# A change to a kernel

A Trainium2 kernel in raw Bass. Each change is traced through the code before it is run; then its result is given, and at the end why.

## The inputs

From the reference program:

~~~python
kernel_name = 'mk_gps_d2_gnn_r16_7c32ef'
~~~

The reference program's inputs, by name, type and shape:

~~~text
x: float32 [6250, 256]
src: int32 [100000]
dst: int32 [100000]
edge_weight: float32 [100000]
L0_gnn_weight: float32 [256, 256]
L0_gnn_bias: float32 [256]
L0_mix_Wq: float32 [256, 256]
L0_mix_bq: float32 [256]
L0_mix_Wk: float32 [256, 256]
L0_mix_bk: float32 [256]
L0_mix_Wv: float32 [256, 256]
L0_mix_bv: float32 [256]
L0_mix_Wo: float32 [256, 256]
L0_mix_bo: float32 [256]
L0_mix_W1: float32 [256, 1024]
L0_mix_b1: float32 [1024]
L0_mix_W2: float32 [1024, 256]
L0_mix_b2: float32 [256]
L0_mix_ln1_g: float32 [256]
L0_mix_ln1_b: float32 [256]
L0_mix_ln2_g: float32 [256]
L0_mix_ln2_b: float32 [256]
L0_ffn_gamma: float32 [256]
L0_ffn_beta: float32 [256]
L0_ffn_Wr: float32 [256, 8]
L0_ffn_br: float32 [8]
L0_ffn_W1: float32 [8, 256, 512]
L0_ffn_b1: float32 [8, 512]
L0_ffn_W2: float32 [8, 512, 256]
L0_ffn_b2: float32 [8, 256]
L1_gnn_W: float32 [256, 256]
L1_gnn_att_src: float32 [4, 64]
L1_gnn_att_dst: float32 [4, 64]
L1_gnn_bias: float32 [256]
L1_mix_w_qkv: float32 [768, 256, 5]
L1_mix_bn_gamma: float32 [768]
L1_mix_bn_beta: float32 [768]
L1_mix_w_dw: float32 [768, 1, 5]
L1_mix_w_pw: float32 [768, 32, 1]
L1_mix_w_res: float32 [256, 512, 1]
L1_mix_b_res: float32 [256]
L1_ffn_sW1: float32 [256, 256]
L1_ffn_sb1: float32 [256]
L1_ffn_sW2: float32 [256, 128]
L1_ffn_sb2: float32 [128]
L1_ffn_sW3: float32 [128, 256]
L1_ffn_sb3: float32 [256]
L1_ffn_eW1: float32 [4, 256, 128]
L1_ffn_eb1: float32 [4, 128]
L1_ffn_eW2: float32 [4, 128, 64]
L1_ffn_eb2: float32 [4, 64]
L1_ffn_eW3: float32 [4, 64, 256]
L1_ffn_eb3: float32 [4, 256]
L1_ffn_gW: float32 [256, 4]
L1_ffn_gb: float32 [4]
~~~

## The kernel

This version passes the check below. Parts that the changes do not touch are left out, as marked.

~~~python
import math
from contextlib import ExitStack
import numpy as np
import concourse.bass as bass
from concourse import mybir
F32 = mybir.dt.float32
I32 = mybir.dt.int32
U32 = mybir.dt.uint32
BF16 = mybir.dt.bfloat16
ALU = mybir.AluOpType
ACT = mybir.ActivationFunctionType
AX = mybir.AxisListType
P = 128
N = 6250
D = 256
T = (N + P - 1) // P
# ... lines 17 to 19 left out
STEPS = 18
# ... lines 21 to 27 left out
NEXP, HID = 8, 512
CQ = 768
TBL = D + 12
# ... lines 31 to 49 left out
def row(ap, parts=P):
# ... lines 51 to 81 left out
def over_pairs(eng, step, first=0, count=T):
# ... lines 83 to 87 left out
def build_edge_tables(nc, g):
    with ExitStack() as ctx:
# ... lines 90 to 104 left out
        turned = ctx.enter_context(nc.psum_tensor("et_turned", [P, 5, P], F32))
# ... lines 106 to 218 left out
def layer0_projections(nc, g):
    with ExitStack() as ctx:
        sb = lambda n, s, d=F32: ctx.enter_context(nc.sbuf_tensor(n, s, d))
        sem = lambda n: g.semaphore(nc, ctx, n)
        bank = lambda n: ctx.enter_context(nc.psum_tensor(n, [P, 512], F32))
# ... lines 224 to 234 left out
        turned, sum_ps = bank("a_turned"), bank("a_sumps")
# ... lines 236 to 248 left out
        def first(t):
# ... lines 250 to 278 left out
        def _(act):
            def copy_turned(t, b):
                act.wait_ge(s["x_turned"], t + 3)
                act.copy(xt[:, b, :, :], turned[:, 0:D].rearrange("p (c n) -> p c n", c=2)).then_inc(s["xt_ready"], 1)
            def step(t, b):
# ... lines 284 to 297 left out
                act.copy(sup[:, b, :], sup_ps[b][:, 0:D]).then_inc(s["sup_ready"], 1)
# ... lines 299 to 304 left out
        def _(dve):
            def norm(t, b):
# ... lines 307 to 354 left out
        def _(pe):
# ... lines 356 to 361 left out
            def sums(t, b):
# ... lines 363 to 390 left out
def layer0_edges_of_any_order(nc, g):
    with ExitStack() as ctx:
        sb = lambda n, s, d=F32: ctx.enter_context(nc.sbuf_tensor(n, s, d))
        sem = lambda n: g.semaphore(nc, ctx, n)
        sums = sb("ga_sums", [P, T, D])
# ... lines 396 to 404 left out
        def _(sp):
            general = sp.value_load(g.general[0:1, 0:1], min_val=0, max_val=1)
            with sp.If(general > 0):
                sp.dma_start(sums[:, :, :], g.x.rearrange("(t p) n -> p t n", p=P)).then_inc(x_in, 16)
# ... lines 409 to 414 left out
                sp.dma_start(g.x_plus.rearrange("(t p) n -> p t n", p=P), sums[:, :, :]).then_inc(stored, 16)
# ... lines 416 to 427 left out
        def _(dve):
            general = dve.value_load(g.general[0:1, 0:1], min_val=0, max_val=1)
            with dve.If(general > 0):
                dve.wait_ge(base_made, 1)
                dve.wait_ge(x_in, 16)
                with dve.Fori(0, EC) as c:
# ... lines 434 to 438 left out
                    with dve.Fori(0, T) as t:
# ... lines 440 to 442 left out
                        mine = sums[:, at, :].rearrange("p a n -> p (a n)")
# ... lines 444 to 456 left out
def layer1_edges_of_any_order(nc, g):
    with ExitStack() as ctx:
        sb = lambda n, s, d=F32: ctx.enter_context(nc.sbuf_tensor(n, s, d))
        sem = lambda n: g.semaphore(nc, ctx, n)
        rows = sb("gb_rows", [P, T, TBL])
        source, target, target_f = sb("gb_source", [P, 1], I32), sb("gb_target", [P, P], I32), sb("gb_targetf", [P, P])
        messages, ones, node_id = sb("gb_messages", [P, TBL]), sb("gb_ones", [P, P]), sb("gb_nodeid", [P, T])
        diagonal, scores = sb("gb_diagonal", [P, 4, P]), sb("gb_scores", [P, 4, P])
        penalty, alpha, turned = sb("gb_penalty", [P, P]), sb("gb_alpha", [P, 4, P]), sb("gb_turned", [P, 4, P])
        top, decay, part = sb("gb_top", [P, 4]), sb("gb_decay", [P, 4]), sb("gb_part", [P, 4])
        scores_ps, turned_ps, product = (ctx.enter_context(nc.psum_tensor("gb_ps" + n, [P, 512], F32)) for n in "abc")
        names = ("constants rows_in edges_in begun messages_in diagonal_ready scores_done alpha_ready exp_ready turned_done turned_ready "
                 "product_done edges_used stored").split()
# ... lines 470 to 472 left out
        def _(sp):
            general = sp.value_load(g.general[0:1, 0:1], min_val=0, max_val=1)
            with sp.If(general > 0):
                sp.dma_start(rows[:, :, :], g.att_table.rearrange("(t p) n -> p t n", p=P)).then_inc(s["rows_in"], 16)
# ... lines 477 to 481 left out
                sp.dma_start(g.att_table.rearrange("(t p) n -> p t n", p=P), rows[:, :, :]).then_inc(s["stored"], 16)
# ... lines 483 to 497 left out
        def _(act):
            general = act.value_load(g.general[0:1, 0:1], min_val=0, max_val=1)
            with act.If(general > 0):
                with act.Fori(0, EC) as c:
                    with act.Fori(0, T) as t:
# ... lines 503 to 506 left out
                        act.copy(turned[:, :, :], turned_ps[:, :].rearrange("p (h n) -> p h n", h=4)).then_inc(s["turned_ready"], 1)
        @block.vector
        def _(dve):
            general = dve.value_load(g.general[0:1, 0:1], min_val=0, max_val=1)
            with dve.If(general > 0):
                dve.wait_ge(s["constants"], 1)
                dve.wait_ge(s["rows_in"], 16)
                with dve.Fori(0, EC) as c:
# ... lines 515 to 517 left out
                    for h in range(4):
                        last = dve.tensor_scalar(diagonal[:, h, :], g.ident[:, :], messages[:, D + h:D + h + 1], None, ALU.mult)
                    last.then_inc(s["diagonal_ready"], 1)
                    dve.wait_ge(s["scores_done"], c + 1)
                    dve.tensor_copy(scores[:, :, :], scores_ps[:, :].rearrange("p (h n) -> p h n", h=4))
                    dve.drain()
                    with dve.Fori(0, T) as t:
                        at = bass.ds(t, 1)
                        mine = rows[:, at, 0:D].rearrange("p a (h n) -> p (a h) n", h=4)
                        highest = rows[:, at, D + 4:D + 8].rearrange("p a n -> p (a n)")
                        weight = rows[:, at, D + 8:D + 12].rearrange("p a n -> p (a n)")
                        dve.tensor_scalar(penalty[:, :], target_f[:, :], node_id[:, at], BIG, ALU.is_equal, ALU.mult)
                        for h in range(4):
                            dve.tensor_scalar(alpha[:, h, :], scores[:, h, :], g.a_dst[:, at, h:h + 1].rearrange("p a n -> p (a n)"), None, ALU.add)
# ... lines 532 to 537 left out
                        dve.tensor_reduce(top[:, :], alpha[:, :, :], AX.X, ALU.max)
# ... lines 539 to 547 left out
                        dve.reduce_sum(part[:, :], alpha[:, :, :], axis=AX.X)
                        dve.tensor_tensor(weight, weight, decay[:, :], ALU.mult)
                        dve.tensor_tensor(mine, mine, decay[:, :].unsqueeze(2).broadcast_to([P, 4, 64]), ALU.mult)
                        dve.drain()
                        dve.tensor_tensor(weight, weight, part[:, :], ALU.add)
# ... lines 553 to 557 left out
        def _(pe):
            general = pe.value_load(g.general[0:1, 0:1], min_val=0, max_val=1)
            with pe.If(general > 0):
                pe.wait_ge(s["constants"], 1)
                with pe.Fori(0, EC) as c:
                    pe.wait_ge(s["diagonal_ready"], c + 1)
                    pe.matmul(scores_ps[:, :], ones[:, :], diagonal[:, :, :].rearrange("p h n -> p (h n)"), start=True, stop=True).then_inc(s["scores_done"], 1)
                    with pe.Fori(0, T) as t:
                        pe.wait_ge(s["exp_ready"], c * T + t + 1)
                        for h in range(4):
                            last = pe.transpose(turned_ps[:, h * P:(h + 1) * P], alpha[:, h, :], g.ident[:, :])
                        last.then_inc(s["turned_done"], 1)
                        pe.wait_ge(s["turned_ready"], c * T + t + 1)
                        for h in range(4):
                            last = pe.matmul(product[:, h * 64:(h + 1) * 64], turned[:, h, :], messages[:, h * 64:(h + 1) * 64], start=True, stop=True)
                        last.then_inc(s["product_done"], 1)
def layer0_graph_and_attention(nc, g):
    with ExitStack() as ctx:
        sb = lambda n, s, d=F32: ctx.enter_context(nc.sbuf_tensor(n, s, d))
        sem = lambda n: g.semaphore(nc, ctx, n)
        bank = lambda n: ctx.enter_context(nc.psum_tensor(n, [P, 512], F32))
# ... lines 579 to 594 left out
        names = ("weights gathers_begun sources_ready spread_ready spread_free messages_free x_free attn_done ratio_ready out_done h1_ready "
                 "turned_done h1t_ready up_done hidden_ready down_done down_used agg_done agg_copied x1_ready").split()
# ... lines 597 to 633 left out
        def _(act):
            def copy_sums(t, b):
                act.wait_ge(s["agg_done"], t + 1)
                act.wait_ge(s["x1_ready"], t)
                act.copy(gathered[:, b, :], agg_ps[:, 0:D]).then_inc(s["agg_copied"], 1)
            def step(t, b, first):
                copy_sums(t, b)
                act.wait_ge(s["turned_done"], t + 1)
                act.copy(h1_t[:, :, :], turned_ps[:, 0:D].rearrange("p (c n) -> p c n", c=2)).then_inc(s["h1t_ready"], 1)
# ... lines 643 to 650 left out
        def _(dve):
# ... lines 652 to 695 left out
            def step(t, b, first, final=False):
# ... lines 697 to 702 left out
                if not first:
# ... lines 704 to 717 left out
        def _(pe):
            def sums(t, b, half):
# ... lines 720 to 729 left out
            def step(t, b, first):
# ... lines 731 to 738 left out
                sums(t, b, 0).then_inc(s["spread_free"], 1)
# ... lines 740 to 744 left out
                sums(t, b, 1).then_inc(s["agg_done"], 1)
# ... lines 746 to 748 left out
                if not first:
# ... lines 750 to 752 left out
                for c in range(2):
                    last = pe.transpose(turned_ps[:, c * P:(c + 1) * P], h1[:, b, c * P:(c + 1) * P], g.ident[:, :])
                last.then_inc(s["turned_done"], 1)
                pe.wait_ge(s["h1t_ready"], t + 1)
                if not first:
# ... lines 758 to 766 left out
def layer0_experts(nc, g):
    with ExitStack() as ctx:
        sb = lambda n, s, d=F32: ctx.enter_context(nc.sbuf_tensor(n, s, d))
        sem = lambda n: g.semaphore(nc, ctx, n)
        bank = lambda n: ctx.enter_context(nc.psum_tensor(n, [P, 512], F32))
# ... lines 772 to 784 left out
        weight = sb("d_weight", [P, 2, NEXP])
        second = sb("d_second", [P, NEXP])
        weight_t = sb("d_weightt", [NEXP, P])
# ... lines 788 to 791 left out
        names = ("weights xe_ready turned_done xet_ready routed gap_ready ratio_ready weight_ready weight_turned "
                 "weightt_ready bias_done bias_used up_done hidden_ready down_done down_used").split()
# ... lines 794 to 812 left out
        def _(act):
            def copy_turned(t, b):
                act.wait_ge(s["turned_done"], t + 1)
                act.copy(xe_t[:, b, :, :], turned_ps[:, 0:D].rearrange("p (c n) -> p c n", c=2)).then_inc(s["xet_ready"], 1)
# ... lines 817 to 819 left out
            def copy_weights(t, b):
                act.wait_ge(s["weight_turned"], t + 1)
                act.copy(weight_t[:, :], weight_ps[0:NEXP, 0:P]).then_inc(s["weightt_ready"], 1)
# ... lines 823 to 841 left out
        def _(dve):
            def rows(t):
                return g.xn[:, bass.ds(t, 1), :].rearrange("p a n -> p (a n)")
            def first_norm(t, b):
                normalise(dve, work[:, :], rows(t), stats[:, :], mv[:, :], rs[:, :], tmp[:, :])
# ... lines 847 to 864 left out
            def weigh(t, b):
# ... lines 866 to 872 left out
                dve.tensor_scalar(weight[:, b, :], g.node[:, 0:NEXP], best_f[:, 0:1], share[:, 0:1], ALU.is_equal, ALU.mult)
                dve.tensor_scalar(second[:, :], g.node[:, 0:NEXP], best_f[:, 1:2], share[:, 1:2], ALU.is_equal, ALU.mult)
                dve.drain()
                dve.tensor_tensor(weight[:, b, :], weight[:, b, :], second[:, :], ALU.add).then_inc(s["weight_ready"], 1)
            def add_expert(t, b, e):
                dve.wait_ge(s["down_done"], t * NEXP + e + 1)
                dve.scalar_tensor_tensor(rows(t), down_ps[e % 2][:, 0:D], weight[:, b, e:e + 1], rows(t), ALU.mult, ALU.add).then_inc(s["down_used"], 1)
                dve.drain()
            def step(t, b, final):
                dve.wait_ge(s["bias_done"], t + 1)
                dve.tensor_tensor(rows(t), rows(t), bias_ps[:, 0:D], ALU.add).then_inc(s["bias_used"], 1)
# ... lines 884 to 902 left out
        def _(pe):
            def turn(t, b):
                pe.wait_ge(s["xe_ready"], t + 1)
                for c in range(2):
                    last = pe.transpose(turned_ps[:, c * P:(c + 1) * P], xe[:, b, c * P:(c + 1) * P], g.ident[:, :])
# ... lines 908 to 913 left out
            def turn_weights(t, b):
                pe.wait_ge(s["weight_ready"], t + 1)
                pe.transpose(weight_ps[0:NEXP, 0:P], weight[:, b, :], g.ident[:, :]).then_inc(s["weight_turned"], 1)
            def biases(t, b):
                pe.wait_ge(s["weightt_ready"], t + 1)
                pe.wait_ge(s["bias_used"], t)
                pe.matmul(bias_ps[:, 0:D], weight_t[:, :], b_2[:, :], start=True, stop=True).then_inc(s["bias_done"], 1)
# ... lines 921 to 951 left out
def layer1_projections(nc, g):
    with ExitStack() as ctx:
        sb = lambda n, s, d=F32: ctx.enter_context(nc.sbuf_tensor(n, s, d))
        sem = lambda n: g.semaphore(nc, ctx, n)
        bank = lambda n: ctx.enter_context(nc.psum_tensor(n, [P, 512], F32))
# ... lines 957 to 970 left out
        names = ("weights valid_made clipped_ready logs_ready pair_ready turned_done pairt_ready projected dst_taken "
                 "table_ready conv_ready stats_taken").split()
# ... lines 973 to 999 left out
        def _(act):
# ... lines 1001 to 1003 left out
            def step(t, b):
                act.wait_ge(s["turned_done"], t + 1)
                act.copy(pair_t[:, b, :, :], turned_ps[:, :].rearrange("p (c n) -> p c n", c=4)).then_inc(s["pairt_ready"], 1)
                act.wait_ge(s["projected"], t + 1)
                act.wait_ge(s["dst_taken"], t + 1)
                act.copy(table[:, b, 0:D + 4], att_ps[:, 0:D + 4]).then_inc(s["table_ready"], 1)
                act.wait_ge(conv_out[b], uses_before(t, b))
                act.wait_ge(s["stats_taken"], t)
                act.copy(conv[:, b, 0:4, :], conv_ps0[:, :].rearrange("p (c n) -> p c n", c=4))
                act.copy(conv[:, b, 4:6, :], conv_ps1[:, 0:2 * P].rearrange("p (c n) -> p c n", c=2)).then_inc(s["conv_ready"], 1)
            over_pairs(act, step)
        @block.vector
        def _(dve):
# ... lines 1017 to 1069 left out
            for c in range(2):
# ... lines 1071 to 1073 left out
                dve.reduce_sum(w_att[:, c, D:D + 8].rearrange("p (k h) -> p k h", k=2), folded[:, :, :, :], axis=AX.X)
                dve.drain()
            def rows(t, b):
# ... lines 1077 to 1081 left out
            def step(t, b, final=False):
                if not final:
                    rows(t + 1, 1 - b)
# ... lines 1085 to 1098 left out
            rows(0, 0)
# ... lines 1100 to 1104 left out
        def _(pe):
            pe.wait_ge(s["weights"], LOADS)
            def step(t, b):
                pe.wait_ge(s["pair_ready"], t + 1)
                pe.wait_ge(s["pairt_ready"], t)
                for k in range(2):
                    for c in range(2):
                        last = pe.transpose(turned_ps[:, (k * 2 + c) * P:(k * 2 + c + 1) * P], pair[:, b, k, c * P:(c + 1) * P], g.ident[:, :])
# ... lines 1113 to 1123 left out
def split_bf16(dve, parts, x, rest):
    dve.tensor_copy(parts[0], x)
    dve.drain()
    dve.tensor_tensor(rest, x, parts[0], ALU.subtract)
    dve.drain()
    dve.tensor_copy(parts[1], rest)
    dve.drain()
    dve.tensor_tensor(rest, rest, parts[1], ALU.subtract)
    dve.drain()
    dve.tensor_copy(parts[2], rest)
def layer1_outputs(nc, g):
    with ExitStack() as ctx:
        sb = lambda n, s, d=F32: ctx.enter_context(nc.sbuf_tensor(n, s, d))
        sem = lambda n: g.semaphore(nc, ctx, n)
        bank = lambda n, d=F32: ctx.enter_context(nc.psum_tensor(n, [P, 2048 // (4 if d == F32 else 2)], d))
# ... lines 1139 to 1144 left out
        score, first = sb("e_score", [P, STEPS, 4]), sb("e_first4", [P, STEPS, 4])
# ... lines 1146 to 1157 left out
        gat_neg, gat = sb("e_gatneg", [P, D]), sb("e_gat", [P, 2, D])
# ... lines 1159 to 1169 left out
        xf, xf_t = sb("e_xf", [P, D]), sb("e_xft", [P, 2, P])
        stats, mv, rs = sb("e_stats", [P, 6]), sb("e_mv", [P, 2]), sb("e_rs", [P, 1])
        s_w1, s_w2, s_w3 = sb("e_sw1", [P, 2, D]), sb("e_sw2", [P, 2, P]), sb("e_sw3", [P, D])
        x_w1, x_w2, x_w3 = sb("e_xw1", [P, 4, 2, P]), sb("e_xw2", [P, 4, 64]), sb("e_xw3", [64, 4, D])
        s_b1, s_b2, x_b1, x_b2 = sb("e_sb1", [P, 2]), sb("e_sb2", [P, 1]), sb("e_xb1", [P, 4]), sb("e_xb2", [64, 4])
        out_b = sb("e_outb", [5, D])
        g_w, g_b = sb("e_gw", [P, 2, 4]), sb("e_gb", [P, 4])
        hid_s, hid_x, hid_s2, hid_x2 = sb("e_hids", [P, 2, P]), sb("e_hidx", [P, 4, P]), sb("e_hids2", [P, P]), sb("e_hidx2", [64, 4, P])
        gate, gate_e, gate_m, gate_s = sb("e_gate", [P, 8]), sb("e_gatee", [P, 4]), sb("e_gatem", [P, 1]), sb("e_gates", [P, 1])
        top, best, best_f, gap, ratio, share = sb("e_top", [P, 8]), sb("e_best", [P, 8], U32), sb("e_bestf", [P, 8]), sb("e_gap", [P, 1]), sb("e_ratio", [P, 1]), sb("e_share", [P, 2])
        weight, second, weight_t = sb("e_weightx", [P, 5]), sb("e_second", [P, 4]), sb("e_weightt", [5, P])
        result = sb("e_result", [P, 2, D])
        st_ps = [bank("e_st0", BF16), bank("e_st1", BF16)]
        sc_ps, agg_ps, m_ps, f_ps = bank("e_sc"), bank("e_aggps"), [bank("e_m0"), bank("e_m1")], [bank("e_f0"), bank("e_f1")]
        names = ("weights identh sources_ready gathers_begun messages_free own_free spread_ready spreadh_ready scores_ready turned_rows rows_ready "
                 "run_ready run_turned st_done st_copied runh_ready picked_done picked_ready nodeh_ready fetched_done fetched_ready "
                 "z_ready ex_ready scaled agg_done gat_neg gat_exp "
# ... lines 1187 to 1193 stand in the diff
        conv_loaded = [sem("e_conv_in0"), sem("e_conv_in1")]
# ... lines 1195 to 1203 stand in the diff
                    parts[chain][part]()
        def turns(eng, turn):
            turn(-1, 1, True, False, False)
            turn(0, 0, True, True, False)
# ... lines 1208 to 1214 left out
        def _(sp):
# ... lines 1216 to 1223 left out
            load(x_w3[:, :, :], g.w["L1_ffn_eW3"].rearrange("e p n -> p e n"))
            load(out_b[0:4, :], g.w["L1_ffn_eb3"])
            load(out_b[4:5, :], row(g.w["L1_ffn_sb3"], 1))
# ... lines 1227 to 1242 left out
            def store(t, b):
                sp.wait_ge(s["result_ready"], t + 1)
# ... lines 1245 to 1262 left out
        def _(pool):
# ... lines 1264 to 1266 left out
            pool.tensor_copy(ident_h[:, :], g.ident[:, :]).then_inc(s["identh"], 1)
# ... lines 1268 to 1282 left out
            def X(t, b):
                def cut(out, norm):
                    inverse_root(r1[:, :], norm, 1e-30, ALU.max)
                    return pool.tensor_scalar(out, r1[:, :], ATANH_MAX, 1.0, ALU.mult, ALU.min)
                def scale_1():
                    pool.wait_ge(s["norm2_ready"], t + 1)
                    cut(scale1[:, :], norm2[:, :]).then_inc(s["scale1_ready"], 1)
                def scale_3():
                    pool.wait_ge(s["norm3_ready"], t + 1)
                    pool.wait_ge(s["ft_ready"], t)
                    cut(scale3[:, :], norm3[:, :]).then_inc(s["scale3_ready"], 1)
                def length():
                    pool.wait_ge(s["norm4_ready"], t + 1)
                    inverse_root(r4[:, :], norm4[:, :], 1e-30, ALU.max)
                    pool.tensor_tensor(length4[:, :], root_in[:, :], r4[:, :], ALU.mult).then_inc(s["length_ready"], 1)
                return {"scale_1": scale_1, "scale_3": scale_3, "length": length}
            def F(t, b):
                def root():
                    pool.wait_ge(s["moments_ready"], t + 1)
                    inverse_root(rs[:, :], mv[:, 1:2], EPS, ALU.add)
                    pool.sem_inc(s["rs_ready"], 1)
                return {"root": root}
            def G(t, b):
# ... lines 1306 to 1312 stand in the diff
                gather(0, 0, part)
            turns(pool, turn)
        @block.scalar
        def _(act):
            def G(t, b):
                def halves():
                    act.wait_ge(s["agg_done"], t)
                    act.wait_ge(s["spread_ready"], t + 1)
                    act.copy(spread_h[:, :, :], spread[:, :, :]).then_inc(s["spreadh_ready"], 1)
                def rows_():
                    act.wait_ge(s["turned_rows"], t + 1)
                    act.copy(rows_t[:, :], sc_ps[0:S4, 0:2 * P]).then_inc(s["rows_ready"], 1)
                def turned():
                    for r in range(3):
                        act.wait_ge(s["st_done"], t * 3 + r + 1)
                        act.copy(spread_t[:, r * 6:r * 6 + 6, :], st_ps[r % 2][:, 0:6 * P].rearrange("p (j n) -> p j n", j=6)).then_inc(s["st_copied"], 1)
                def picks():
                    act.wait_ge(s["picked_done"], t + 1)
                    act.copy(picked[:, :, :], sc_ps[:, 0:STEPS * 13].rearrange("p (j n) -> p j n", j=STEPS)).then_inc(s["picked_ready"], 1)
                def fetches():
                    act.wait_ge(s["fetched_done"], t + 1)
                    act.copy(fetched[:, :, :], sc_ps[:, 0:STEPS * 24].rearrange("p (j n) -> p j n", j=STEPS)).then_inc(s["fetched_ready"], 1)
                def exps():
                    act.wait_ge(s["z_ready"], t + 1)
                    act.activation(ex[:, b, :], z[:, :], ACT.Exp).then_inc(s["ex_ready"], 1)
                def elu():
                    act.wait_ge(s["gat_neg"], t + 1)
                    act.activation(gat_neg[:, :], gat_neg[:, :], ACT.Exp).then_inc(s["gat_exp"], 1)
                return {"halves": halves, "rows": rows_, "turned": turned, "picks": picks, "fetches": fetches, "exps": exps, "elu": elu}
            def X(t, b):
                def relu():
                    act.wait_ge(conv_loaded[b], uses_before(t, b))
                    for c in range(6):
                        last = act.activation(conv_in[:, b, c, :], conv_in[:, b, c, :], ACT.Relu, bias=bn_b[:, c:c + 1], scale=bn_a[:, c:c + 1])
                    last.then_inc(s["h_in"], 1)
                def copies():
                    flat = cat[:, :, :].rearrange("p a n -> p (a n)")
                    act.wait_ge(s["mixed_ready"], t)
                    for r in range(2):
                        act.wait_ge(s["m_done"], t * 2 + r + 1)
                        act.copy(flat[:, r * 384:r * 384 + 384], m_ps[0][:, 0:384])
                        act.copy(flat[:, CQ + r * 384:CQ + r * 384 + 384], m_ps[1][:, 0:384]).then_inc(s["m_copied"], 1)
                    act.drain()
                    act.activation(squares[:, :], flat, ACT.Square, accum_out=norm2[:, :]).then_inc(s["norm2_ready"], 1)
                def scale():
                    act.wait_ge(s["scale1_ready"], t + 1)
                    act.activation(cat[:, :, 0:64], cat[:, :, 0:64], ACT.Relu, scale=scale1[:, :])
                    act.activation(cat[:, :, 64:96], cat[:, :, 64:96], ACT.Copy, scale=scale1[:, :]).then_inc(s["scaled_cat"], 1)
                def square3():
                    act.wait_ge(s["mixed_ready"], t + 1)
                    act.activation(squares[:, 0:512], mixed[:, :, :].rearrange("p a n -> p (a n)"), ACT.Square, accum_out=norm3[:, :]).then_inc(s["norm3_ready"], 1)
                def turned():
                    act.wait_ge(s["mixed_turned"], t + 1)
                    act.copy(mixed_t[:, :, :], f_ps[0][:, :].rearrange("p (c n) -> p c n", c=4)).then_inc(s["mixedt_ready"], 1)
                def square4():
                    act.drain()
                    act.wait_ge(s["ft_ready"], t + 1)
                    act.activation(squares[:, 0:D], ft[:, :], ACT.Square, accum_out=norm4[:, :]).then_inc(s["norm4_ready"], 1)
                def tanh():
                    act.wait_ge(s["length_ready"], t + 1)
                    act.activation(tanh4[:, :], length4[:, :], ACT.Tanh).then_inc(s["tanh_ready"], 1)
                return {"relu": relu, "copies": copies, "scale": scale, "square3": square3, "turned": turned, "square4": square4, "tanh": tanh}
# ... lines 1375 to 1381 stand in the diff
                        act.activation(hid_s[:, c, :], f_ps[1][:, c * P:(c + 1) * P], ACT.Relu, bias=s_b1[:, c:c + 1])
                    for e in range(4):
                        last = act.activation(hid_x[:, e, :], f_ps[0][:, e * P:(e + 1) * P], ACT.Relu, bias=x_b1[:, e:e + 1])
                    last.then_inc(s["hidden1_ready"], 1)
                def gates():
                    act.wait_ge(s["gate_max"], t + 1)
                    act.activation(gate_e[:, :], gate[:, 0:4], ACT.Exp, bias=gate_m[:, :], accum_out=gate_s[:, :]).then_inc(s["gate_exp"], 1)
                def layer_2():
                    act.wait_ge(s["hidden2"], t + 1)
                    act.activation(hid_s2[:, :], f_ps[1][:, 0:P], ACT.Relu, bias=s_b2[:, :])
                    for e in range(4):
                        last = act.activation(hid_x2[:, e, :], f_ps[0][0:64, e * P:(e + 1) * P], ACT.Relu, bias=x_b2[:, e:e + 1])
                    last.then_inc(s["hidden2_ready"], 1)
                def ratios():
                    act.wait_ge(s["gap_ready"], t + 1)
                    act.activation(ratio[:, :], gap[:, :], ACT.Exp).then_inc(s["ratio_ready"], 1)
                def weights():
# ... lines 1399 to 1406 stand in the diff
                one_turn(ORDER, (G, X, F), t, b, on)
            turns(act, turn)
        @block.vector
        def _(dve):
            def rows(t):
# ... lines 1412 to 1416 left out
            def G(t, b):
                at = bass.ds(t * STEPS, STEPS)
                def build():
                    dve.wait_ge(s["agg_done"], t)
                    dve.wait_ge(s["spreadh_ready"], t)
# ... lines 1422 to 1424 left out
                    dve.tensor_copy(first[:, :, :], wide(g.e_first[:, at], 4)).then_inc(s["scores_ready"], 1)
                def scan():
                    dve.wait_ge(s["rows_ready"], t + 1)
                    dve.tensor_tensor_scan(run[:, :], rows_t[:, P:2 * P], rows_t[:, 0:P], -BIG, ALU.add, ALU.max).then_inc(s["run_ready"], 1)
                def last_of_run():
# ... lines 1430 to 1436 left out
                def node_max():
# ... lines 1438 to 1445 left out
                    dve.tensor_reduce(top_src[:, :], picked_sum[:, :, :].rearrange("p j h -> p h j"), AX.X, ALU.max)
# ... lines 1447 to 1461 left out
                def exponents():
# ... lines 1463 to 1474 left out
                def scale():
# ... lines 1476 to 1482 left out
                def finish():
# ... lines 1484 to 1497 left out
                    dve.tensor_scalar(gat_neg[:, :], agg[:, :], 0.0, None, ALU.min).then_inc(s["gat_neg"], 1)
                    dve.sem_inc(s["own_free"], 1)
                def elu():
                    dve.wait_ge(s["gat_exp"], t + 1)
                    dve.scalar_tensor_tensor(gat[:, b, :], agg[:, :], 0.0, gat_neg[:, :], ALU.max, ALU.add)
# ... lines 1503 to 1505 left out
                return {"build": build, "scan": scan, "last_of_run": last_of_run, "node_max": node_max, "exponents": exponents, "scale": scale, "finish": finish, "elu": elu}
            def X(t, b):
                def attend():
                    dve.wait_ge(s["scaled_cat"], t + 1)
                    dve.wait_ge(s["mixedt_ready"], t)
                    dve.wait_ge(s["norm3_ready"], t)
                    q, k, v = cat[:, :, 0:32], cat[:, :, 32:64], cat[:, :, 64:96]
                    dve.tensor_scalar(divisor[:, :, :], v, 1e-15, None, ALU.add)
                    dve.reduce_sum(k_sum[:, :], k, axis=AX.X)
                    dve.drain()
                    dve.reciprocal(divisor[:, :, :], divisor[:, :, :])
                    dve.tensor_tensor(mixed[:, :, :], v, wide(k_sum[:, :], 32), ALU.mult)
                    dve.drain()
                    dve.tensor_tensor(mixed[:, :, :], mixed[:, :, :], q, ALU.mult)
                    dve.drain()
                    dve.tensor_tensor(mixed[:, :, :], mixed[:, :, :], divisor[:, :, :], ALU.mult).then_inc(s["mixed_ready"], 1)
                def tangent():
                    dve.wait_ge(s["res_done"], t + 1)
                    dve.wait_ge(s["scale3_ready"], t + 1)
                    dve.scalar_tensor_tensor(ft[:, :], f_ps[1][:, 0:D], scale3[:, :], b_res[:, :], ALU.mult, ALU.add).then_inc(s["ft_ready"], 1)
                def sum_up():
                    dve.wait_ge(s["tanh_ready"], t + 1)
                    dve.scalar_tensor_tensor(radius4[:, :], tanh4[:, :], MAXNORM, r4[:, :], ALU.min, ALU.mult)
                    dve.tensor_tensor(gat[:, b, :], gat[:, b, :], rows(t), ALU.add)
                    dve.drain()
                    dve.scalar_tensor_tensor(rows(t), ft[:, :], radius4[:, :], gat[:, b, :], ALU.mult, ALU.add)
                    dve.drain()
                    dve.sem_inc(s["x3_ready"], 1)
                return {"attend": attend, "tangent": tangent, "sum_up": sum_up}
            def F(t, b):
                def moments():
                    dve.bn_stats(stats[:, :], rows(t))
                    dve.drain()
                    dve.bn_aggr(mv[:, :], stats[:, :]).then_inc(s["moments_ready"], 1)
                def norm():
                    dve.wait_ge(s["rs_ready"], t + 1)
                    dve.wait_ge(s["xf_turned"], t)
                    dve.tensor_scalar(xf[:, :], rows(t), mv[:, 0:1], rs[:, :], ALU.subtract, ALU.mult)
                    dve.drain()
                    dve.sem_inc(s["xf_ready"], 1)
                def gate_1():
# ... lines 1547 to 1549 left out
                    dve.tensor_reduce(gate_m[:, :], gate[:, 0:4], AX.X, ALU.max)
                    dve.drain()
                    dve.tensor_scalar(gate_m[:, :], gate_m[:, :], -1.0, None, ALU.mult).then_inc(s["gate_max"], 1)
                def gate_2():
# ... lines 1554 to 1564 left out
                def gate_3():
# ... lines 1566 to 1569 left out
                    dve.drain()
                    dve.tensor_tensor(share[:, 1:2], share[:, 0:1], ratio[:, :], ALU.mult)
                    dve.drain()
                    dve.tensor_scalar(weight[:, 0:4], g.node[:, 0:4], best_f[:, 0:1], share[:, 0:1], ALU.is_equal, ALU.mult)
                    dve.tensor_scalar(second[:, :], g.node[:, 0:4], best_f[:, 1:2], share[:, 1:2], ALU.is_equal, ALU.mult)
# ... lines 1575 to 1596 stand in the diff
            dve.memset(weight[:, 4:5], 1.0)
            dve.sem_inc(s["messages_free"], 2)
            dve.wait_ge(s["weights"], LOADS)
            for c in range(6):
                dve.bn_aggr(bn_mv[:, c, :], g.conv_stats[:, c, :, :].rearrange("p a n -> p (a n)"))
# ... lines 1602 to 1622 left out
        def _(pe):
            def G(t, b):
                def scores():
                    pe.wait_ge(s["scores_ready"], t + 1)
                    pe.wait_ge(s["fetched_ready"], t)
                    pe.transpose(sc_ps[0:S4, 0:P], score[:, :, :].rearrange("p j h -> p (j h)"), g.ident[:, :])
                    pe.transpose(sc_ps[0:S4, P:2 * P], first[:, :, :].rearrange("p j h -> p (j h)"), g.ident[:, :]).then_inc(s["turned_rows"], 1)
                def turn_spread():
                    pe.wait_ge(s["spreadh_ready"], t + 1)
                    for r in range(3):
                        if r == 0:
                            pe.wait_ge(s["st_copied"], t * 3)
                        if r == 2:
                            pe.wait_ge(s["st_copied"], t * 3 + 1)
                        for j in range(6):
                            last = pe.transpose(st_ps[r % 2][:, j * P:(j + 1) * P], spread_h[:, r * 6 + j, :], ident_h[:, :])
                        last.then_inc(s["st_done"], 1)
                def turn_run():
                    pe.wait_ge(s["run_ready"], t + 1)
                    pe.transpose(sc_ps[:, 2 * P:2 * P + S4], run[:, :], g.ident[0:S4, 0:S4]).then_inc(s["run_turned"], 1)
                def pick():
                    pe.wait_ge(s["runh_ready"], t + 1)
                    for j in range(STEPS):
                        last = pe.matmul(sc_ps[:, j * 13:(j + 1) * 13], spread_h[:, j, :], run_h[:, j, :], start=True, stop=True)
                    last.then_inc(s["picked_done"], 1)
                def fetch():
                    pe.wait_ge(s["nodeh_ready"], t + 1)
                    pe.wait_ge(s["st_copied"], t * 3 + 3)
                    for j in range(STEPS):
                        last = pe.matmul(sc_ps[:, j * 24:(j + 1) * 24], spread_t[:, j, :], node_h[:, :, :].rearrange("p k n -> p (k n)"), start=True, stop=True)
                    last.then_inc(s["fetched_done"], 1)
                def sums():
                    for half in range(2):
                        pe.wait_ge(s["scaled"], t * 2 + half + 1)
                        if half == 0:
                            pe.wait_ge(s["gat_neg"], t)
                        for j in range(half * HALF, half * HALF + HALF):
                            last = pe.matmul(agg_ps[:, 0:D + 4], spread[:, j, :], messages[:, b, j, 0:D + 4], start=j == 0, stop=j == STEPS - 1)
                    last.then_inc(s["agg_done"], 1)
                    pe.wait_ge(s["agg_done"], t + 1)
                    pe.sem_inc(s["messages_free"], 1)
                return {"scores": scores, "turn_spread": turn_spread, "turn_run": turn_run, "pick": pick, "fetch": fetch, "sums": sums}
# ... lines 1665 to 1670 stand in the diff
                            pe.transpose(m_ps[0][:, c * P:(c + 1) * P], conv_in[:, b, r * 3 + c, :], g.ident[:, :])
                        for c in range(3):
                            last = pe.matmul(m_ps[1][:, c * P:(c + 1) * P], conv_in[:, b, r * 3 + c, :], w_pw[:, r * 3 + c, :], start=True, stop=True)
                        last.then_inc(s["m_done"], 1)
                    pe.wait_ge(s["m_done"], t * 2 + 2)
# ... lines 1676 to 1682 stand in the diff
                def residual():
                    pe.wait_ge(s["mixedt_ready"], t + 1)
                    for c in range(4):
                        last = pe.matmul(f_ps[1][:, 0:D], mixed_t[:, c, :], w_res[:, c, :], start=c == 0, stop=c == 3)
# ... lines 1687 to 1702 stand in the diff
                        for c in range(2):
                            pe.matmul(f_ps[1][:, o * P:(o + 1) * P], s_w1[:, c, o * P:(o + 1) * P], xf_t[:, c, :], start=c == 0, stop=c == 1)
                    for e in range(4):
                        for c in range(2):
                            last = pe.matmul(f_ps[0][:, e * P:(e + 1) * P], x_w1[:, e, c, :], xf_t[:, c, :], start=c == 0, stop=c == 1)
                    last.then_inc(s["hidden1"], 1)
                def layer_2():
                    pe.wait_ge(s["hidden1_ready"], t + 1)
                    for c in range(2):
                        pe.matmul(f_ps[1][:, 0:P], s_w2[:, c, :], hid_s[:, c, :], start=c == 0, stop=c == 1)
                    for e in range(4):
# ... lines 1714 to 1734 stand in the diff
            turns(pe, turn)
WEIGHTS = ['L0_gnn_weight', 'L0_gnn_bias', 'L0_mix_Wq', 'L0_mix_bq', 'L0_mix_Wk', 'L0_mix_bk', 'L0_mix_Wv', 'L0_mix_bv',
           'L0_mix_Wo', 'L0_mix_bo', 'L0_mix_W1', 'L0_mix_b1', 'L0_mix_W2', 'L0_mix_b2', 'L0_mix_ln1_g', 'L0_mix_ln1_b',
           'L0_mix_ln2_g', 'L0_mix_ln2_b', 'L0_ffn_gamma', 'L0_ffn_beta', 'L0_ffn_Wr', 'L0_ffn_br', 'L0_ffn_W1',
# ... lines 1739 to 1743 left out
def build(nc, g, stages=99):
    with ExitStack() as ctx:
        sb = lambda n, s, d=F32: ctx.enter_context(nc.sbuf_tensor(n, s, d))
        g.ident = sb("ident", [P, P])
# ... lines 1748 to 1752 left out
        g.e_dst, g.e_weight, g.e_last, g.e_first = (sb("e_" + n, [P, T * STEPS]) for n in ("dst", "weight", "last", "first"))
# ... lines 1754 to 1794 left out
    arrays.update(x=x, src=src, dst=dst, ew=ew)
# ... lines 1796 to 1799 left out
def kernel(**inputs):
# ... lines 1801 to 1806 left out
    build(nc, g)
# ... lines 1808 to 1810 left out
~~~

## The check

Each version is built for the chip and then run in the instruction-level simulator with its race detector on. The run must end, and the outputs must be finite and agree with the reference within bounds. A version can fail by a data race, a semaphore race, a deadlock, NaN or inf, wrong values, a read of memory that it has not written, or a refusal by the build. The simulator fills memory that was never written with NaN and refuses most reads of bytes that still belong to an earlier tile. The race detector takes semaphore waits and drains, with what follows from them, as order. Queue order serves between TensorE's matmuls and transposes, except in the row-tile case below; on another engine it does not order a compute instruction's write after an earlier compute instruction's read, whatever the distance. It also counts as data races, when nothing orders them, two engines on one PSUM bank and 32-partition quadrant, reads included; two matmuls from different row tiles of one tiling mode into one bank and quadrant; and two Pool instructions in which different Q7 cores both read or both write the same 16 partitions, the cores being counted from each operand's start partition. A wait on an engine's compute instruction covers its earlier compute instructions. Most reads of SBUF or PSUM bytes last written under another tensor's name are refused, padding included.

## Change 1, to the kernel above

~~~diff
--- before.py
+++ after.py
@@ -1187,7 +1187,7 @@
                  "bn_ready h_in lifted m_done m_copied norm2_ready scale1_ready scaled_cat mixed_ready norm3_ready mixed_turned mixedt_ready res_done "
                  "ft_ready norm4_ready length_ready tanh_ready x3_ready "
                  "roots_begun scale3_ready moments_ready rs_ready xf_ready xf_turned xft_ready hidden1 hidden1_ready hidden2 hidden2_ready gate_max gate_exp gap_ready ratio_ready weight_ready weight_turned weightt_ready "
-                 "shared_done expert_done expert_used result_ready").split()
+                 "expert_done expert_used result_ready").split()
         s = {n: sem("e_" + n) for n in names}
         messages_in = [sem("e_messages_in0"), sem("e_messages_in1")]
         own_in = [sem("e_own_in0"), sem("e_own_in1")]
@@ -1195,9 +1195,11 @@
         result_out = [sem("e_result_out0"), sem("e_result_out1")]
         LOADS = 16 * 28
         block = ctx.enter_context(nc.Block())
+        def expert_ps(e):
+            return (f_ps[0], m_ps[0])[e // 2][:, e % 2 * D:(e % 2 + 1) * D]
         def one_turn(order, chains, t, b, on):
             G, X, F = chains
-            parts = {"G": G(t + 1, 1 - b) if on[0] else {}, "X": X(t, b) if on[1] else {}, "F": F(t - 1, 1 - b) if on[2] else {}}
+            parts = {"G": G(t + 1, 1 - b) if on[0] else {}, "Y": X(t + 1, 1 - b) if on[0] else {}, "X": X(t, b) if on[1] else {}, "F": F(t - 1, 1 - b) if on[2] else {}}
             for name in order:
                 chain, part = name.split(".")
                 if part in parts[chain]:
@@ -1306,7 +1308,7 @@
                 if isinstance(t, int) and t >= T - 1:
                     return {}
                 return {"first": lambda: gather(t + 1, 1 - b, 0), "second": lambda: gather(t + 1, 1 - b, 1), "third": lambda: gather(t + 1, 1 - b, 2)}
-            ORDER = "F.root G.first X.scale_1 G.second X.scale_3 G.third X.length".split()
+            ORDER = "F.root G.first X.scale_3 G.second X.length G.third Y.scale_1".split()
             def turn(t, b, *on):
                 one_turn(ORDER, (G, X, F), t, b, on)
             for part in range(3):
@@ -1375,7 +1377,7 @@
             def F(t, b):
                 def turned():
                     act.wait_ge(s["xf_turned"], t + 1)
-                    act.copy(xf_t[:, :, :], f_ps[0][:, 0:D].rearrange("p (c n) -> p c n", c=2)).then_inc(s["xft_ready"], 1)
+                    act.copy(xf_t[:, :, :], m_ps[0][:, 0:D].rearrange("p (c n) -> p c n", c=2)).then_inc(s["xft_ready"], 1)
                 def layer_1():
                     act.wait_ge(s["hidden1"], t + 1)
                     for c in range(2):
@@ -1399,8 +1401,8 @@
                     act.wait_ge(s["weight_turned"], t + 1)
                     act.copy(weight_t[:, :], m_ps[0][0:5, 0:P]).then_inc(s["weightt_ready"], 1)
                 return {"turned": turned, "layer_1": layer_1, "gates": gates, "layer_2": layer_2, "ratios": ratios, "weights": weights}
-            ORDER = ("G.halves G.rows F.turned X.relu X.copies G.turned F.layer_1 F.gates X.scale G.picks F.layer_2 F.ratios X.square3 "
-                     "G.fetches F.weights X.turned G.exps X.square4 X.tanh G.elu").split()
+            ORDER = ("G.rows F.turned G.halves X.square3 X.turned G.turned G.picks F.layer_1 X.square4 X.tanh Y.relu F.gates G.fetches "
+                     "F.layer_2 F.ratios G.exps F.weights Y.copies Y.scale G.elu").split()
             act.wait_ge(s["weights"], LOADS)
             act.wait_ge(s["bn_ready"], 1)
             def turn(t, b, *on):
@@ -1575,22 +1577,19 @@
                     dve.drain()
                     dve.tensor_tensor(weight[:, 0:4], weight[:, 0:4], second[:, :], ALU.add).then_inc(s["weight_ready"], 1)
                 def outputs():
-                    dve.wait_ge(s["shared_done"], t + 1)
+                    dve.wait_ge(s["expert_done"], t + 1)
                     dve.wait_ge(result_out[b], uses_before(t, b))
                     res = result[:, b, :]
                     dve.tensor_tensor(res, rows(t), f_ps[1][:, 0:D], ALU.add)
-                    for e, ps_ in enumerate((f_ps[0], m_ps[0], m_ps[1], f_ps[0])):
+                    for e in range(4):
                         dve.drain()
-                        dve.wait_ge(s["expert_done"], t * 4 + e + 1)
-                        last = dve.scalar_tensor_tensor(res, ps_[:, 0:D], weight[:, e:e + 1], res, ALU.mult, ALU.add)
-                        if e < 3:
-                            last.then_inc(s["expert_used"], 1)
+                        dve.scalar_tensor_tensor(res, expert_ps(e), weight[:, e:e + 1], res, ALU.mult, ALU.add)
                     dve.drain()
                     dve.sem_inc(s["expert_used"], 1)
                     dve.sem_inc(s["result_ready"], 1)
                 return {"moments": moments, "norm": norm, "gate_1": gate_1, "gate_2": gate_2, "gate_3": gate_3, "outputs": outputs}
-            ORDER = ("F.moments G.build F.norm G.scan G.last_of_run F.gate_1 G.node_max X.attend F.gate_2 G.exponents F.gate_3 "
-                     "F.outputs G.scale X.tangent G.finish X.sum_up G.elu").split()
+            ORDER = ("F.moments G.build F.norm G.scan X.attend G.last_of_run G.node_max X.tangent F.gate_1 G.exponents F.gate_2 F.gate_3 "
+                     "G.scale F.outputs X.sum_up G.finish G.elu").split()
             def turn(t, b, *on):
                 one_turn(ORDER, (G, X, F), t, b, on)
             dve.memset(gate[:, :], -1.0)
@@ -1665,6 +1664,8 @@
             def X(t, b):
                 def lift():
                     pe.wait_ge(s["h_in"], t + 1)
+                    if not (isinstance(t, int) and t < 1):
+                        pe.wait_ge(s["expert_used"], t - 1)
                     for r in range(2):
                         pe.wait_ge(s["m_copied"], t * 2 + r)
                         for c in range(3):
@@ -1676,7 +1677,8 @@
                     pe.sem_inc(s["lifted"], 1)
                 def turn_mixed():
                     pe.wait_ge(s["mixed_ready"], t + 1)
-                    pe.wait_ge(s["expert_used"], t * 4)
+                    if not (isinstance(t, int) and t < 1):
+                        pe.wait_ge(s["expert_used"], t - 1)
                     for c in range(4):
                         last = pe.transpose(f_ps[0][:, c * P:(c + 1) * P], mixed[:, c * 4:c * 4 + 4, :].rearrange("p a n -> p (a n)"), g.ident[:, :])
                     last.then_inc(s["mixed_turned"], 1)
@@ -1687,16 +1689,19 @@
                     last.then_inc(s["res_done"], 1)
                 return {"lift": lift, "turn_mixed": turn_mixed, "residual": residual}
             def F(t, b):
+                def of_next(value, most):
+                    return min(value, most) if isinstance(t, int) else value
                 def turned():
                     pe.wait_ge(s["xf_ready"], t + 1)
-                    pe.wait_ge(s["mixedt_ready"], t + 1)
+                    pe.wait_ge(s["m_copied"], of_next(2 * t + 4, 2 * T))
                     for c in range(2):
-                        last = pe.transpose(f_ps[0][:, c * P:(c + 1) * P], xf[:, c * P:(c + 1) * P], g.ident[:, :])
+                        last = pe.transpose(m_ps[0][:, c * P:(c + 1) * P], xf[:, c * P:(c + 1) * P], g.ident[:, :])
                     last.then_inc(s["xf_turned"], 1)
                 def layer_1():
                     pe.wait_ge(s["xft_ready"], t + 1)
-                    pe.wait_ge(s["ft_ready"], t + 1)
-                    pe.wait_ge(s["gat_neg"], T if isinstance(t, int) and t == T - 1 else t + 2)
+                    pe.wait_ge(s["mixedt_ready"], of_next(t + 2, T))
+                    pe.wait_ge(s["ft_ready"], of_next(t + 2, T))
+                    pe.wait_ge(s["gat_neg"], of_next(t + 2, T))
                     for c in range(2):
                         pe.matmul(agg_ps[:, 264:268], xf_t[:, c, :], g_w[:, c, :], start=c == 0, stop=c == 1)
                     for o in range(2):
@@ -1714,21 +1719,19 @@
                         last = pe.matmul(f_ps[0][0:64, e * P:(e + 1) * P], x_w2[:, e, :], hid_x[:, e, :], start=True, stop=True)
                     last.then_inc(s["hidden2"], 1)
                 def weights():
-                    pe.wait_ge(s["m_copied"], 2 * T if isinstance(t, int) and t == T - 1 else t * 2 + 4)
                     pe.wait_ge(s["weight_ready"], t + 1)
                     pe.transpose(m_ps[0][0:5, 0:P], weight[:, :], g.ident[:, :]).then_inc(s["weight_turned"], 1)
                 def outputs():
                     pe.wait_ge(s["hidden2_ready"], t + 1)
                     pe.wait_ge(s["weightt_ready"], t + 1)
                     pe.matmul(f_ps[1][:, 0:D], hid_s2[:, :], s_w3[:, :], start=True, stop=False)
-                    pe.matmul(f_ps[1][:, 0:D], weight_t[:, :], out_b[:, :], start=False, stop=True).then_inc(s["shared_done"], 1)
-                    for e, ps_ in enumerate((f_ps[0], m_ps[0], m_ps[1], f_ps[0])):
-                        if e == 3:
-                            pe.wait_ge(s["expert_used"], t * 4 + 1)
-                        pe.matmul(ps_[:, 0:D], hid_x2[:, e, :], x_w3[:, e, :], start=True, stop=True).then_inc(s["expert_done"], 1)
+                    pe.matmul(f_ps[1][:, 0:D], weight_t[:, :], out_b[:, :], start=False, stop=True)
+                    for e in range(4):
+                        last = pe.matmul(expert_ps(e), hid_x2[:, e, :], x_w3[:, e, :], start=True, stop=True)
+                    last.then_inc(s["expert_done"], 1)
                 return {"turned": turned, "layer_1": layer_1, "layer_2": layer_2, "weights": weights, "outputs": outputs}
-            ORDER = ("G.scores F.turned G.turn_run X.lift G.turn_spread F.layer_1 G.pick F.layer_2 G.fetch F.weights F.outputs "
-                     "X.turn_mixed X.residual G.sums").split()
+            ORDER = ("G.scores F.turned G.turn_run X.turn_mixed X.residual G.pick F.layer_1 G.turn_spread G.fetch F.layer_2 F.weights "
+                     "F.outputs Y.lift G.sums").split()
             def turn(t, b, *on):
                 one_turn(ORDER, (G, X, F), t, b, on)
             pe.wait_ge(s["weights"], LOADS)
~~~

### Trace

1. The hunks, in order.
   - Names: the semaphore `shared_done` goes.
   - `expert_ps(e)` places experts 0 and 1 in the two 256-column halves of `f_ps[0]`, and 2 and 3 in those of `m_ps[0]`. `one_turn` gains chain "Y" = X(t+1, 1-b), on with G.
   - Pool ORDER: X.scale_1 becomes Y.scale_1 and moves last.
   - ACT `F.turned` reads `m_ps[0]` in place of `f_ps[0]`. ACT ORDER is rewritten, with Y.relu, Y.copies, Y.scale.
   - DVE `outputs` waits once on `expert_done`. `expert_used` now rises by 1 per tile. DVE ORDER is rewritten.
   - PE `lift` and `turn_mixed` wait `expert_used` >= t-1.
   - PE `F.turned` writes `m_ps[0]` and waits `m_copied`. `layer_1` waits `mixedt_ready`, `ft_ready` and `gat_neg` at min(t+2, T) or t+2.
   - PE `weights` loses its `m_copied` wait. PE `outputs` uses `expert_ps`. PE ORDER is rewritten.

2. Expert banks. Each slice is 256 fp32, so two fill one 2 KiB bank: `f_ps[0]` 0:256 and 256:512, likewise `m_ps[0]`. Does the second `start=True` spoil the first? The Trainium skill's PSUM page says the flag clears bits over the bank, not data. Each expert is one complete matmul and nothing accumulates afterwards, so the values stand. DVE reads only after `last.then_inc(s["expert_done"], 1)`, and matmuls complete in program order. Closed.

3. `expert_used` counts. F(k) raises it to k+1. In turn t, X(t).turn_mixed wants t-1, reached by F(t-2) in the previous turn. Y.lift is X(t+1) and wants t, reached by F(t-1) in this turn. For turn 1 the values are 0 and 1; for turn 10 they are 9 and 10. DVE `F.outputs` waits only for PE `F.outputs`, which precedes Y.lift on PE. These counts close.

4. `m_ps[0]` users. In turn t, `F.turned` is F(t-1) and waits `m_copied` >= 2(t-1)+4 = 2t+2. That is both copies of X(t), made as Y in the turn before. ACT copies it out before `xft_ready`; PE `layer_1` waits for that, so `weights` overwrites afterwards. `weightt_ready` precedes the experts. Closed.

5. Prologue. `turn(-1, 1, True, False, False)` runs G(0) and Y = X(0, 0). `lift` for t=0 skips the `expert_used` wait, and `copies` waits `mixed_ready` >= 0. The SP loads that Y.relu needs are in lines left out. Turn 0 runs G(1), Y(1), X(0), with no F. `X.attend` wants `scaled_cat` >= 1, which Y.scale gave in turn -1. On the printed lines these two turns contain no circular wait.

6. The first turn with all chains is t=1: G(2), Y(2), X(1), F(0). Does each queue's new order permit the others to advance? The parts in question are:
   - PE: `X.turn_mixed X.residual G.pick F.layer_1 G.turn_spread G.fetch`
   - ACT: `X.square3 X.turned G.turned G.picks F.layer_1`
   - DVE: `X.attend G.last_of_run G.node_max X.tangent F.gate_1`

7. PE at `F.layer_1` for F(0): `pe.wait_ge(s["ft_ready"], of_next(t + 2, T))` wants 2. `ft_ready` rises only in `X.tangent`, once per X tile. X(0) gave 1 in turn 0, so the second must come from DVE's X(1).tangent in this same turn. The neighbouring waits are satisfiable: `mixedt_ready` >= 2 comes from ACT's `X.turned`, which precedes `G.turned`; `gat_neg` >= 2 came from G(1) in turn 0.

8. DVE before `X.tangent`. `G.scan` gets `rows_ready` from ACT's first part. `X.attend` gets `scaled_cat` >= 2 from Y.scale of turn 0. `G.last_of_run` follows PE's `turn_run`, already issued. Next is `G.node_max`, which reduces `picked_sum` into `top_src`. Its opening lines, including any wait, are left out. By name and order `picked_sum` derives from `picked`, whose only printed writer is ACT's `picks`, signalling `picked_ready`. So `node_max` for G(2) needs `picked_ready` >= 3.

9. ACT before `G.picks`. `X.square3` and `X.turned` need `mixed_ready` and `mixed_turned`, both available. Then comes `G.turned` for G(2): `act.wait_ge(s["st_done"], t * 3 + r + 1)`, that is 7, 8, 9. Turns -1 and 0 left `st_done` at 6. The seventh increment comes from PE's `turn_spread` for G(2), which stands after `F.layer_1` in PE's queue. `picked_done` is already raised by `G.pick`, but ACT's FIFO cannot reach `G.picks`.

10. Does anything break the loop? PE `F.layer_1` waits for DVE `X.tangent`; DVE is held earlier at `G.node_max` by ACT `G.picks`; ACT is held earlier at `G.turned` by PE `turn_spread`; PE issues that only after `F.layer_1`. `X.tangent`'s own inputs, `res_done` and `scale3_ready`, do arrive: Pool's `X.scale_3` needs only `norm3_ready`, besides earlier gathers. They do not help, since DVE has not reached that part. `ft_ready` has no other incrementer among the printed lines. In turn 0 F is absent, so the loop is missing there. From turn 1 on it is closed whatever the timing.

11. Remaining places. `agg_ps[:, 264:268]` is written after `gat_neg` covers the previous G, and `G.sums` waits `scaled`, which DVE reaches after `gate_1`. `f_ps[1]` is overwritten by `layer_1` only after the `ft_ready` wait. `X.square4` keeps its `act.drain()`. No printed line there shows a race ahead of turn 1.

12. Weighing. The bank reuse is guarded by step 2 to 4's waits. The order lists form a four-part cycle across PE, DVE and ACT in the first full turn, independent of timing. The one unseen link is `node_max`'s wait on `picked_ready`; without it that part would read `picked` unordered with ACT, which the passing version could not do. The forecast is a deadlock in turn 1.

Verdict before the run: it deadlocks (chance of passing: 3 in 100).

### Result

The version failed with a data race.

~~~text
RaceCondition: Single-core race (core 0)
READ(e_spreadh) without proper synchronization with prior op WRITE(e_spreadh) which is Activation instruction #2748, but this READ is only synchronized with Activation instructions through #2747.
Prior Instruction I-5131 : ACT TensorCopy wait:S[e_spread_ready]>=1 out=[dt.bfloat16@e_spreadh_set:[[2304, 128], [1, 2304]]] in=[dt.float32@e_spread_set:[[2304, 128], [1, 2304]]]  update:S[e_spreadh_ready]++1
Current Instruction I-6485 :  PE Matmult wait:S[e_runh_ready]>=1 out=[dt.float32@e_sc_set:[[512, 128], [1, 13]]] in=[dt.bfloat16@e_runh_set:[[234, 128], [1, 13]], dt.bfloat16@e_spreadh_set:[[2304, 128], [1, 128]]] start_tensor_calc=True stop_tensor_calc=True tile_size=(128, 128) tile_position=(0, 0) 
~~~

## Trying a fix

The message names ACT #2748, the `halves` copy into `spread_h` (I-5131, `e_spread_ready` >= 1, so tile 0), and PE matmul I-6485, which is `pick` waiting only `e_runh_ready` >= 1. PE is ordered through ACT #2747, likely the `rows_` copy behind `scan`. Change 1 put `G.rows` before `G.halves` on ACT and `G.pick` before `G.turn_spread` on PE, so `turn_spread`'s `spreadh_ready` wait comes too late. Steps 7 to 10 separately found a cycle through `F.layer_1`, which this race preceded. A wait added to `pick` would cure only the race. `G.turn_spread` must precede `G.pick` and `F.layer_1`, but follow `X.turn_mixed`, because its third round needs ACT `G.turned`, queued behind `X.turned`. `fetch` already waits `st_copied`.

~~~diff
--- before.py
+++ after.py
@@ -1731,5 +1731,5 @@
                     last.then_inc(s["expert_done"], 1)
                 return {"turned": turned, "layer_1": layer_1, "layer_2": layer_2, "weights": weights, "outputs": outputs}
-            ORDER = ("G.scores F.turned G.turn_run X.turn_mixed X.residual G.pick F.layer_1 G.turn_spread G.fetch F.layer_2 F.weights "
+            ORDER = ("G.scores F.turned G.turn_run X.turn_mixed X.residual G.turn_spread G.pick F.layer_1 G.fetch F.layer_2 F.weights "
                      "F.outputs Y.lift G.sums").split()
             def turn(t, b, *on):
~~~

`turn_spread` waits `spreadh_ready` >= t+1, so `pick` inherits the order. Its `st_copied` wait needs ACT `G.turned`, whose predecessors need only PE parts already issued. Then `G.picks`, `node_max` and `X.tangent` can run, and `F.layer_1` gets `ft_ready`. No count or space changes. The risk is a second fault: unseen SP loads for Y.relu, unseen gather waits, or a left-out DVE part relying on the former order. The printed chains close, so a pass is likelier than not. Chance of passing: 77 in 100.

The patched version passed the check.

The run confirms that moving `G.turn_spread` clears the race and that nothing else fails in the simulator; the patched version was not run on a chip. The patch cures the fault, giving up `G.pick` and `F.layer_1` ahead of `G.turn_spread`. "`G.turn_spread` must precede `G.pick`" is too strong: with its own wait, `pick` could come first. The forecast's "need only PE parts already issued" omits DVE's `X.attend` and the `spread_ready` wait of `G.halves`, which no PE line raises and whose increment stands in lines left out. The cycle was never run alone.

## Why change 1 failed

The rule that decides is the check's: a wait on an engine's compute instruction covers its earlier compute instructions, not later ones. Two protections stood before the change: PE ran `G.turn_spread`, with its `spreadh_ready` wait, ahead of `G.pick`, and ACT ran `G.halves` ahead of `G.rows`. A chip would be exposed too: by the Trainium skill's architecture page engines run in parallel and meet only through semaphores, so the matmuls may read bytes not yet written.

The trace in hindsight. Step 5 searched the prologue for circular waits only. Step 9 then took `picked_done` as raised by `G.pick` without asking who orders `spread_h` for it, and step 11's "No printed line there shows a race ahead of turn 1" is false. Step 1 had reduced the ACT and PE lists to "rewritten". Two uses of "only" leave out printed waits: step 3 omits `dve.wait_ge(result_out[b], uses_before(t, b))` in DVE `outputs`, and step 10 omits `pool.wait_ge(s["ft_ready"], t)` in `scale_3`, which X(0) had already met in turn 0.

The printed lines showed the race: old ACT `G.halves G.rows` against new `G.rows F.turned G.halves`; old PE `G.turn_spread F.layer_1 G.pick` against new `G.pick F.layer_1 G.turn_spread`. The read happens in turn -1, two turns before the forecast deadlock.

The cycle of steps 6 to 10 recounts correctly on the printed lines, given `node_max`'s unseen wait, but was not run: the race stopped the run first. The patched version lacks it, since `G.turn_spread` now precedes `F.layer_1`, letting ACT reach `G.picks`.

To carry over. When per-engine order lists are permuted, check for every moved part which operands were covered only by a neighbour's earlier wait or by an earlier instruction on the producer's queue, starting with the prologue turn, before searching for cycles.
